# A change to a kernel

A Trainium2 kernel in Tile. Each change is traced through the code before it is run; then its result is given, and at the end why.

## The reference

~~~python
import numpy as np
import jax
import jax.numpy as jnp
def _softmax(x, axis=-1):
    return jax.nn.softmax(x, axis=axis)
def _gelu(x):
    return jax.nn.gelu(x, approximate=True)
def _silu(x):
    return jax.nn.silu(x)
def _sigmoid(x):
    return jax.nn.sigmoid(x)
def _layernorm(x, axis=-1, eps=1e-05):
    m = jnp.mean(x, axis=axis, keepdims=True)
    v = jnp.var(x, axis=axis, keepdims=True)
    return (x - m) / jnp.sqrt(v + eps)
def _scatter_add(tgt, idx, src, axis=0):
    return tgt.at[idx].add(src)
def _segment_sum(src, seg, n):
    return jax.ops.segment_sum(src, seg, n)
kernel_name = 'mk_gnn_preln_d2_gnn_r8_7d0ddf'
def setup_inputs(seed: int=0):
    np.random.seed(seed)
    _w = jnp.asarray
    def _rec_inputs():
        import jax
        import jax.numpy as jnp
        _gk = jax.random.key(seed)
        x = -0.0003019 + 1 * jax.random.normal(jax.random.fold_in(_gk, 1), (1250, 1024), jnp.float32)
        _s = jax.random.randint(jax.random.fold_in(_gk, 2), (20000,), 0, 1250, jnp.int32)
        _d = jax.random.randint(jax.random.fold_in(_gk, 3), (20000,), 0, 1250, jnp.int32)
        _loop = jnp.arange(1250, dtype=jnp.int32)
        src = jnp.concatenate([_s, _d, _loop])
        dst = jnp.concatenate([_d, _s, _loop])
        _o = jnp.argsort(dst, stable=True)
        src = src[_o]
        dst = dst[_o]
        edge_type_2 = jax.random.randint(jax.random.fold_in(_gk, 13), (41250,), 0, 2, jnp.int32)
        return (x, src, dst, edge_type_2)
    x, src, dst, edge_type_2 = _rec_inputs()
    def _L0_gnn_setup():
        import jax, jax.numpy as jnp
        import numpy as np
        D_MODEL = 1024
        D_FF = 286
        NUM_REL = 2
        EPS = 1e-06
        def t5_layer_norm(x, weight):
            var = jnp.mean(jnp.square(x.astype(jnp.float32)), axis=-1, keepdims=True)
            return weight * (x * jax.lax.rsqrt(var + EPS))
        def rgcn_conv(x, edge_index, edge_type, W_rel, W_root, bias):
            N = x.shape[0]
            src, dst = (edge_index[0], edge_index[1])
            h_src = x[src]
            out = x @ W_root + bias
            for r in range(NUM_REL):
                w = (edge_type == r).astype(x.dtype)
                msg = h_src @ W_rel[r] * w[:, None]
                sums = jax.ops.segment_sum(msg, dst, num_segments=N)
                cnt = jax.ops.segment_sum(w, dst, num_segments=N)
                out = out + sums / jnp.maximum(cnt, 1.0)[:, None]
            return out
        key = jax.random.key(seed)
        ks = jax.random.split(key, 8)
        N, E = (2500, 40000)
        hidden_states = jax.random.normal(ks[0], (N, D_MODEL), dtype=jnp.float32)
        edge_index = jax.random.randint(ks[1], (2, E), 0, N, dtype=jnp.int64)
        edge_type = jax.random.randint(ks[2], (E,), 0, NUM_REL, dtype=jnp.int64)
        ln_weight = jnp.ones((D_MODEL,), dtype=jnp.float32)
        W_rel = jax.random.normal(ks[3], (NUM_REL, D_MODEL, D_FF), dtype=jnp.float32) * (1.0 / np.sqrt(D_MODEL))
        W_root = jax.random.normal(ks[4], (D_MODEL, D_FF), dtype=jnp.float32) * (1.0 / np.sqrt(D_MODEL))
        conv_bias = jnp.zeros((D_FF,), dtype=jnp.float32)
        wo_weight = jax.random.normal(ks[5], (D_FF, D_MODEL), dtype=jnp.float32) * (1.0 / np.sqrt(D_FF))
        return {'hidden_states': hidden_states, 'edge_index': edge_index, 'edge_type': edge_type, 'ln_weight': ln_weight, 'W_rel': W_rel, 'W_root': W_root, 'conv_bias': conv_bias, 'wo_weight': wo_weight}
    _L0_gnn_all = _L0_gnn_setup()
    _L0_gnn_in = {k: v for k, v in _L0_gnn_all.items() if k in ('ln_weight', 'W_rel', 'W_root', 'conv_bias', 'wo_weight')}
    del _L0_gnn_all
    def _L1_gnn_setup():
        import jax, jax.numpy as jnp
        import numpy as np
        NEG_SLOPE = 0.1
        EPS = 1e-05
        key = jax.random.key(seed)
        k1, k2, k3, k4, k5 = jax.random.split(key, 5)
        N, E, DIN, DOUT = (1250, 20000, 1024, 1024)
        x = jax.random.normal(k1, (N, DIN), dtype=jnp.float32)
        W = jax.random.normal(k2, (DIN, DOUT), dtype=jnp.float32) * 0.02
        a = jax.random.normal(k3, (1, 2 * DOUT), dtype=jnp.float32) * 0.02
        src = jax.random.randint(k4, (E,), 0, N, dtype=jnp.int64)
        dst = jax.random.randint(k5, (E,), 0, N, dtype=jnp.int64)
        return {'x': x, 'W': W, 'a': a, 'src': src, 'dst': dst}
    _L1_gnn_all = _L1_gnn_setup()
    _L1_gnn_in = {k: v for k, v in _L1_gnn_all.items() if k in ('W', 'a')}
    del _L1_gnn_all
    return {'x': x, 'src': src, 'dst': dst, 'edge_type_2': edge_type_2, 'L0_gnn_ln_weight': _L0_gnn_in['ln_weight'], 'L0_gnn_W_rel': _L0_gnn_in['W_rel'], 'L0_gnn_W_root': _L0_gnn_in['W_root'], 'L0_gnn_conv_bias': _L0_gnn_in['conv_bias'], 'L0_gnn_wo_weight': _L0_gnn_in['wo_weight'], 'L1_gnn_W': _L1_gnn_in['W'], 'L1_gnn_a': _L1_gnn_in['a']}
def reference(x, src, dst, edge_type_2, L0_gnn_ln_weight, L0_gnn_W_rel, L0_gnn_W_root, L0_gnn_conv_bias, L0_gnn_wo_weight, L1_gnn_W, L1_gnn_a):
    import jax
    import jax.numpy as jnp
    def _L0_gnn_ref(hidden_states, edge_index, edge_type, ln_weight, W_rel, W_root, conv_bias, wo_weight):
        import jax, jax.numpy as jnp
        import numpy as np
        D_MODEL = 1024
        D_FF = 286
        NUM_REL = 2
        EPS = 1e-06
        def t5_layer_norm(x, weight):
            var = jnp.mean(jnp.square(x.astype(jnp.float32)), axis=-1, keepdims=True)
            return weight * (x * jax.lax.rsqrt(var + EPS))
        def rgcn_conv(x, edge_index, edge_type, W_rel, W_root, bias):
            N = x.shape[0]
            src, dst = (edge_index[0], edge_index[1])
            h_src = x[src]
            out = x @ W_root + bias
            for r in range(NUM_REL):
                w = (edge_type == r).astype(x.dtype)
                msg = h_src @ W_rel[r] * w[:, None]
                sums = jax.ops.segment_sum(msg, dst, num_segments=N)
                cnt = jax.ops.segment_sum(w, dst, num_segments=N)
                out = out + sums / jnp.maximum(cnt, 1.0)[:, None]
            return out
        norm_x = t5_layer_norm(hidden_states, ln_weight)
        y = jax.nn.elu(rgcn_conv(norm_x, edge_index, edge_type, W_rel, W_root, conv_bias))
        y = y @ wo_weight
        return hidden_states + y
    def _L1_gnn_ref(x, W, a, src, dst):
        import jax, jax.numpy as jnp
        import numpy as np
        NEG_SLOPE = 0.1
        EPS = 1e-05
        N = x.shape[0]
        d = W.shape[1]
        h = x @ W
        a_l, a_r = (a[0, :d], a[0, d:])
        al = h @ a_l
        ar = h @ a_r
        e = jnp.exp(-jax.nn.leaky_relu(al[src] + ar[dst], negative_slope=NEG_SLOPE))
        rowsum = jax.ops.segment_sum(e, src, num_segments=N)
        h_prime = jax.ops.segment_sum(e[:, None] * h[dst], src, num_segments=N)
        h_prime = h_prime / (rowsum[:, None] + EPS)
        return jax.nn.elu(h_prime)
    edge_index = jnp.stack([src, dst])
    h = jnp.maximum(_layernorm(x, axis=-1), 0.0)
    x = x + _L0_gnn_ref(h, edge_index, edge_type_2, L0_gnn_ln_weight, L0_gnn_W_rel, L0_gnn_W_root, L0_gnn_conv_bias, L0_gnn_wo_weight)
    h = jnp.maximum(_layernorm(x, axis=-1), 0.0)
    x = x + _L1_gnn_ref(h, L1_gnn_W, L1_gnn_a, src, dst)
    return x
_drawn_inputs = setup_inputs
def setup_inputs(seed=0):
    import zlib
    import numpy as np
    out = dict(_drawn_inputs(seed))
    spreads = {'L0_gnn_ln_weight': (1.0, 0.2), 'L0_gnn_conv_bias': (0.0, 0.1)}
    factors = {'L1_gnn_a': 8.0}
    for name, (base, spread) in spreads.items():
        noise = np.random.default_rng([zlib.crc32(name.encode()), seed]).standard_normal(out[name].shape)
        drawn = base * np.exp(spread * noise) if base else spread * noise
        out[name] = jnp.asarray(drawn.astype(out[name].dtype))
    for name, factor in factors.items():
        out[name] = (out[name] * factor).astype(out[name].dtype)
    return out
~~~

## The kernel

This version passes the check below. Parts that the changes do not touch are left out, as marked.

~~~python
from contextlib import ExitStack
import concourse.bass as bass
import concourse.tile as tile
from concourse import mybir
from concourse.masks import make_identity
from concourse._compat import with_exitstack
F32 = mybir.dt.float32
F16 = mybir.dt.float16
BF16 = mybir.dt.bfloat16
I32 = mybir.dt.int32
U16 = mybir.dt.uint16
AF = mybir.ActivationFunctionType
ALU = mybir.AluOpType
AX = mybir.AxisListType
PSUM = bass.MemoryType.PSUM
def _bcast_rows(ap, n_part, width, offset=0):
    return bass.AP(tensor=ap.tensor, offset=ap.offset + offset, ap=[[0, n_part], [1, width]])
F32R = mybir.dt.float32r
N = 1250
T = 10
ROWS = [min(128, N - t * 128) for t in range(T)]
PE_ = 125
J = 3
GE = J * PE_
NG = 110
W = 16
NPAD = 1280
def general_arm(tc, out_ctx, x, src, dst, etype, ln_w, w_rel, w_root, conv_bias, wo, w_gat, a_gat, out,
                ident, ones, eps5, eps6, const, wt, xs_full, cnt_raw):
    nc = tc.nc
    ctx = out_ctx
    N, D = x.shape
    E = src.shape[0]
    F = w_root.shape[1]
    P = 125
    T = N // P
    NCH = E // P
    QP = 110
    J = NCH // QP
    U = 8
    KD = D // 128
# ... lines 42 to 45 left out
    xs = [t_[:P] for t_ in xs_full]
    cnt = cnt_raw.bitcast(U16)[:P, :T * 2 * N].rearrange("p (t r n) -> p t r n", t=T, r=2)
    lnw = const.tile([128, KD], F32, name="lnw_g")
    bias = const.tile([P, F], F32, name="bias_g")
    wpool_ctx = ExitStack()
    wo_p = wpool_ctx.enter_context(tc.tile_pool(name="wo_p", bufs=1, side="right"))
    wcat = [w[:, :3 * F] for w in wt]
    wo_sb = wo_p.tile([128, 3, D], F32, name="wo_g")
    with ExitStack() as ec:
        ep = ec.enter_context(tc.tile_pool(name="ep", bufs=1))
# ... lines 56 to 76 left out
        meta = ep.tile([P, NCH + U, 2], F32, name="meta")
# ... lines 78 to 81 left out
        keys = ep.tile([P, T, 2, 128], F16, name="keys")
        nc.gpsimd.iota(keys, pattern=[[P, T], [N, 2], [1, 128]], base=-N, channel_multiplier=0,
                       allow_small_or_imprecise_dtypes=True)
# ... lines 85 to 92 left out
        lo = ep.tile([QP, J], F32, name="lo")
        nc.vector.tensor_reduce(lo, dstf, AX.X, ALU.min)
        nc.vector.tensor_scalar_add(lo, lo, -float(P))
        hi = ep.tile([QP, J], F32, name="hi")
# ... lines 97 to 102 left out
        ends = ep.tile([QP, 2, T, J], F32, name="ends")
# ... lines 104 to 108 left out
        with tc.tile_pool(name="eps", bufs=2, space=PSUM) as eps:
# ... lines 110 to 161 left out
    yh = ctx.enter_context(tc.tile_pool(name="yh", bufs=1))
    ps = ctx.enter_context(tc.tile_pool(name="ps", bufs=2, space=PSUM))
    sm = ctx.enter_context(tc.tile_pool(name="sm", bufs=4))
    def small(name):
        return sm.tile([P, 1], F32, name=name)
# ... lines 167 to 178 left out
        nc.scalar.activation(h, xt, AF.Relu, bias=nmr, scale=rstd)
        return h
    def transposed(work, h, scale):
        hT = work.tile([128, KD, P], F32, name="hT")
        for g in range(KD // 4):
            pt = ps.tile([128, 4, 128], F32, name="tp", bufs=4)
# ... lines 185 to 201 left out
    with tc.tile_pool(name="work1", bufs=1) as work:
# ... lines 203 to 215 left out
        def products(t, kept):
            hT, rms = kept
            py = ps.tile([P, 2, 512], F32, name="mm")
# ... lines 219 to 234 left out
    with tc.tile_pool(name="work2", bufs=1) as work:
# ... lines 236 to 243 left out
                    pt = ps.tile([128, 4, 128], F32, name="tp", bufs=4)
# ... lines 245 to 250 left out
        def means(t, both):
            pm = ps.tile([P, 2, 512], F32, name="mm")
# ... lines 253 to 258 left out
            for r in range(2):
                inv = small("inv")
# ... lines 261 to 271 left out
            pt = ps.tile([128, 4, 128], F32, name="tp", bufs=4)
# ... lines 273 to 277 left out
            po = ps.tile([P, 2, 512], F32, name="mm")
# ... lines 279 to 285 left out
    hs = {}
    n_al = const.tile([P, T], F32, name="n_al")
    n_ar = const.tile([P, T], F32, name="n_ar")
    with tc.tile_pool(name="work3", bufs=1) as work:
        a_sb = work.tile([P, 2, D], F32, name="a_sb", bufs=1)
        nc.scalar.dma_start(a_sb.rearrange("p a d -> p (a d)"), _bcast_rows(a_gat, P, 2 * D))
        def product(t, hT):
            ph = ps.tile([P, 2, 512], F32, name="mm")
# ... lines 294 to 297 left out
            hg = yh.tile([P, D], F32, name=f"h{t}", tag=f"yh{t}")
# ... lines 299 to 306 left out
    with tc.tile_pool(name="work4", bufs=1) as work:
        rows = work.tile([P, T, P], F32, name="rows", bufs=1)
        for g0 in range(0, T, 4):
            n = min(4, T - g0)
            pt = ps.tile([128, 4, 128], F32, name="tp", bufs=4)
# ... lines 312 to 315 left out
        def weights(s, _):
            cols = slice(s * P, (s + 1) * P)
            c = work.tile([P, T, P], F32, name="c")
            nc.vector.tensor_tensor(c, cnt[:, :, 0, cols], cnt[:, :, 1, cols], ALU.add)
            z = work.tile([P, T, P], F32, name="z")
            nc.vector.tensor_tensor(z, rows[:, s:s + 1, :].to_broadcast([P, T, P]),
                                    n_ar[:, :, None].to_broadcast([P, T, P]), ALU.add)
            nc.vector.scalar_tensor_tensor(z, z, 0.1, z, op0=ALU.mult, op1=ALU.min)
            nc.vector.scalar_tensor_tensor(z, c, 1e30, z, op0=ALU.mult, op1=ALU.min)
            nc.scalar.activation(z, z, AF.Exp)
            nc.vector.tensor_mul(c, c, z)
            return c
        def sums(s, c):
            pp = ps.tile([P, 2, 512], F32, name="mm")
            prs = ps.tile([128, 4, 128], F32, name="tp", bufs=4)
            for t in range(T):
                st, sp = t == 0, t == T - 1
                nc.tensor.matmul(prs[:P, 0, 0:1], c[:, t, :], ones[:P], start=st, stop=sp)
                for n in range(2):
                    nc.tensor.matmul(pp[:, n, :], c[:, t, :], hs[t][:, n * 512:(n + 1) * 512],
                                     start=st, stop=sp)
            inv = small("inv")
            nc.vector.tensor_scalar_add(inv, prs[:P, 0, 0:1], 1e-5)
            nc.vector.reciprocal(inv, inv)
            hp = work.tile([P, D], F32, name="hp")
            nc.vector.tensor_scalar(hp, pp.rearrange("p a b -> p (a b)"), inv, None, op0=ALU.mult)
            ex = work.tile([P, D], F32, name="ex")
            nc.vector.tensor_scalar_min(ex, hp, 0.0)
            nc.scalar.activation(ex, ex, AF.Exp)
            nc.vector.scalar_tensor_tensor(ex, ex, -1.0, xs[s], op0=ALU.add, op1=ALU.add)
            nc.vector.scalar_tensor_tensor(ex, hp, 0.0, ex, op0=ALU.max, op1=ALU.add)
# ... lines 347 to 353 stand in the diff
    F = w_root.shape[1]
# ... lines 355 to 360 stand in the diff
    ps = ctx.enter_context(tc.tile_pool(name="ps", bufs=2, space=PSUM))
    sm = ctx.enter_context(tc.tile_pool(name="sm", bufs=4))
    def small(name):
        return sm.tile([128, 1], F32, name=name)
    def bank(name, dtype=F32):
        return ps.tile([128, 4, 128], dtype, name=name, tag="tp", bufs=3)
    def own_bank(name):
        return ps.tile([128, 4, 128], F32, name=name, tag="own", bufs=1)
    def norm_relu(work, xt, n):
# ... lines 370 to 373 left out
        nc.vector.bn_aggr(mv[:n], st[:n])
        rstd = small("rstd")
        nc.scalar.activation(rstd[:n], mv[:n, 1:2], AF.Sqrt, bias=eps5[:n], scale=1.0)
# ... lines 377 to 383 stand in the diff
        hT = work.tile([128, KD, 128], F32, name="hT", bufs=2)
        for g in range(KD // 4):
            pt = bank("tp")
            for i in range(4):
                k = 4 * g + i
                nc.tensor.transpose(pt[:, i, :n], h[:n, k * 128:(k + 1) * 128], ident[:n, :n])
            o = hT[:, 4 * g:4 * g + 4, :n]
            if (g + turn) % 2 == 0:
                nc.scalar.activation(o, pt[:, :, :n], AF.Copy)
            else:
                nc.vector.tensor_copy(o, pt[:, :, :n])
        return hT
# ... lines 396 to 402 stand in the diff
        idle = own_bank("idle")
        for _ in range(12):
            nc.tensor.matmul(idle[:, 0, :], ident, ident, start=True, stop=True)
        loads(0)
        nc.sync.dma_start(rows, edges)
        nc.sync.dma_start(firsts_at, _bcast_rows(firsts, 128, NG))
        loads(1)
        work = c1.enter_context(tc.tile_pool(name="work1", bufs=2))
        c1.enter_context(tc.manual_schedule(
            engines={mybir.EngineType.PE, mybir.EngineType.DVE, mybir.EngineType.Activation}))
        los = {}
        def low_hots(q):
            los[q // 2] = hot.tile([PE_, 128, 2 * J], BF16, name="lo", bufs=2)
# ... lines 416 to 479 left out
                hTs[t] = work.tile([128, KD, 128], F32, name="hT", bufs=2), []
# ... lines 481 to 485 left out
        def scaled(t, g):
            n, (hT, pts) = ROWS[t], hTs[t]
            for i in range(4):
                k = 4 * g + i
                nc.scalar.activation(hT[:, k, :n], pts[g][:, i, :n], AF.Copy, scale=lnw[:, k:k + 1])
        def residual(t):
            n = ROWS[t]
            nc.gpsimd.dma_start(xs[t][:n], hs_.pop(t)[:n], accum_op=ALU.add)
        def first_part(t):
# ... lines 495 to 501 stand in the diff
                y0[:n].rearrange("p (a b) -> p a b", a=2), py[:n, :, F:F + HF], rms[:n],
                bias[:n].rearrange("p (a b) -> p a b", a=2), op0=ALU.mult, op1=ALU.add,
            )
            nc.scalar.activation(yb[:n, 0, :, :F], py[:n, :, :F], AF.Copy, scale=rms[:n])
            nc.gpsimd.memset(yb[:n, 0, :, F:F + 1], 1.0)
        def second_part(t):
            n, py, yb, rms = ROWS[t], pys.pop(t), ybs[t], rmss.pop(t)
            rest = work.tile([128, D], F32, name="rest", tag="rest", bufs=1)[:, :2 * F].rearrange("p (r f) -> p r f", r=2)
# ... lines 510 to 513 left out
        def third_part(t):
            n, rest, yb = ROWS[t], rests_.pop(t), ybs[t]
# ... lines 516 to 526 left out
        nc.vector.scalar_tensor_tensor(keys, block, float(W), d, op0=ALU.mult, op1=ALU.add)
# ... lines 528 to 589 left out
            pys[t] = ps.tile([128, 2, 512], F32, name="mm")
# ... lines 591 to 608 left out
                done = max(done, want)
        for part in (first_part, second_part, third_part):
            part(T - 1)
    wg = wt
# ... lines 613 to 625 stand in the diff
    os2 = [meta[:, 288 * i:288 * i + F] for i in range(2)]
    a_of = [turned("a").rearrange("p k n -> p (k n)") for _ in range(2)]
    def load_weights(k):
        nc.sync.dma_start(w2[k][:, :, :H], w_gat[k * 128:(k + 1) * 128, :].rearrange("p (h c) -> p h c", h=2))
# ... lines 630 to 633 left out
    for (f0, f1), w in zip(FB, wo_of):
        nc.sync.dma_start(w, wo[f0:f1, :])
    for i in range(4):
        nc.sync.dma_start(rest_w[32 * i:32 * i + FR], wo[256:F, :])
    for k in range(2, KD):
# ... lines 639 to 645 stand in the diff
        nc.vector.tensor_tensor(wo4[64:], rest_w[64:], high_w[64:], ALU.subtract)
    def score_column(k, i):
        nc.vector.scalar_tensor_tensor(spare.rearrange("p (h c) -> p h c", h=2), w2[k][:, :, :H], -1.0,
                                       a_of[i].rearrange("p (h c) -> p h c", h=2), op0=ALU.mult,
                                       op1=ALU.mult, accum_out=w2[k][:, i, H:])
    def means(t):
        n = ROWS[t]
        pm = ps.tile([128, 2, 512], F32, name="mm")
# ... lines 654 to 662 left out
        inv = sm.tile([128, 2], F32, name="inv2")
# ... lines 664 to 672 left out
    def elu(t, o):
# ... lines 674 to 679 left out
        high, low = r[:n, 0::2, :FR], r[:n, 1::2, :FR]
# ... lines 681 to 694 left out
    def way_back(t, turned_o):
        n = ROWS[t]
        oT, rT = turned_o
        po = ps.tile([128, 2, 512], F32, name="mm")
        for c in range(2):
            cs = slice(c * 512, (c + 1) * 512)
            for i in range(2):
                nc.tensor.matmul(po[:n, c, :], oT[:, i, :n], wo_of[i][:, cs], start=(i == 0), stop=False)
            nc.tensor.matmul(po[:n, c, :], rT[:, :n], wo4[:, cs], start=False, stop=True)
        return po
# ... lines 705 to 710 stand in the diff
    nc.vector.memset(score, 0.0)
    n_al, n_ar = score[:, 0, :], score[:, 1, :]
    rows = meta[:, D + 2:D + 2 + T * 128].rearrange("p (t n) -> p t n", t=T)
    def three(name):
# ... lines 715 to 728 stand in the diff
        for i, (c0, c1) in enumerate(CUTS):
            o = pp[:n, i, :c1 - c0] if i < 2 else p3[:n, :c1 - c0]
            for k in range(KD):
                nc.tensor.matmul(o, hT[:, k, :n], wg[k][:, c0:c1], start=(k == 0), stop=(k == KD - 1))
        new_h(t)
        hg = hs[t]
# ... lines 735 to 742 stand in the diff
    def weight_sums(k):
        nc.vector.tensor_tensor(t1s[k], w12[k], w11[k], ALU.subtract)
        nc.vector.tensor_tensor(t2s[k], w22[k], t1s[k], ALU.subtract)
        nc.vector.tensor_tensor(t4s[k], w21[k], t2s[k], ALU.subtract)
    def last_weight_sums():
        for k in range(KH):
# ... lines 749 to 762 left out
    def turn_second(i):
# ... lines 764 to 766 left out
        for g in range(2):
            pt = bank("tp")
            p["p2"].append(pt)
            for k in range(4):
                c = 4 * g + k
                nc.tensor.transpose(pt[:, k, :n], h[:n, c * 128:(c + 1) * 128], ident[:n, :n])
        p["s1"], p["s2"] = s12[:, 0], s12[:, 1]
        p["a2"] = turned("a2")
        nc.scalar.activation(p["a2"][:, 4:, :n], p["p2"][1][:, :, :n], AF.Copy)
        nc.vector.tensor_tensor(p["s1"][:, :, :n], p["p2"][0][:, :, :n], p["a2"][:, 4:, :n], ALU.add)
        nc.vector.tensor_tensor(p["s2"], p["s1"], p["a1"][:, :4, :], ALU.subtract)
# ... lines 778 to 784 stand in the diff
        c0, c1 = JS[j]
        for k in range(KH):
            nc.tensor.matmul(o[:a.shape[2], :c1 - c0], a[:, k, :], b[k][:, c0:c1], start=(start and k == 0),
                             stop=(k == KH - 1), skip_group_check=not start)
# ... lines 789 to 823 left out
    def p3(i, j):
# ... lines 825 to 827 left out
        nc.vector.tensor_tensor(o, o, u["z"][:, :u["m"]], ALU.add)
    def row(t):
        pt = bank("tp")
        nc.tensor.transpose(pt[:, 0, :], n_al[:, t:t + 1].to_broadcast([128, 128]), ident)
        nc.vector.tensor_copy(rows[:, t, :], pt[:, 0, :])
# ... lines 833 to 907 stand in the diff
    def turn(t):
        hTs[t] = transposed(work, hs_.pop(t), ROWS[t], 0)
    hs_ = {}
    columns = [(k, i) for k in range(KD) for i in range(2)]
    def some_columns(n):
        for _ in range(n):
            if columns:
                score_column(*columns.pop(0))
    with tc.manual_schedule(
            engines={mybir.EngineType.PE, mybir.EngineType.DVE, mybir.EngineType.Activation}):
# ... lines 918 to 934 left out
    norm(1)
    add_back(T - 2, way_back(T - 2, oTs.pop(T - 2)))
    oTs[T - 1] = turn_back(T - 1, os_.pop(T - 1))
# ... lines 938 to 943 stand in the diff
    add_back(T - 1, way_back(T - 1, oTs.pop(T - 1)))
# ... lines 945 to 956 stand in the diff
    p1(*order[0])
    for (i, j), after in zip(order, order[1:] + [None]):
        p2(i, j)
# ... lines 960 to 966 left out
        if after:
            p1(*after)
            if j == 1:
                turn_second(i + 1)
        p4(i, j)
        p3(i, j)
# ... lines 973 to 990 stand in the diff
    tc: tile.TileContext,
    x: bass.AP,
    src: bass.AP,
    dst: bass.AP,
    etype: bass.AP,
# ... lines 996 to 1007 left out
):
    nc = tc.nc
    D = x.shape[1]
    F = w_root.shape[1]
    KD = D // 128
# ... lines 1013 to 1021 stand in the diff
    def loads(part):
        if part == 0:
            for c in (slice(0, 512), slice(512, D)):
                nc.sync.dma_start(xs[0][:, c], x[:128, c])
        for k in range(1) if part == 0 else range(1, KD):
# ... lines 1027 to 1034 left out
    eps5 = const.tile([128, 1], F32, name="eps5")
    nc.vector.memset(eps5, 1e-5)
    eps6 = const.tile([128, 1], F32, name="eps6")
    nc.vector.memset(eps6, 1e-6)
    ones = const.tile([128, 1], F32, name="ones")
    lnw = const.tile([128, KD], F32, name="lnw")
    nc.scalar.dma_start(lnw, lnw_cols)
    nc.scalar.activation(ones, eps5, AF.Sqrt)
    bias = const.tile([128, F], F32, name="bias")
    ident = const.tile([128, 128], F32, name="ident")
    make_identity(nc, ident)
    n_odd = const.tile([1, 1], I32, name="n_odd")
    meta = const.tile([128, 2376], F32, name="meta")
    parts, at = [], 0
# ... lines 1049 to 1051 left out
    keys = parts[0].rearrange("p (q j) -> p q j", j=J)
    lows = parts[1].bitcast(F16).rearrange("p (q j) -> p q j", j=J)
    hot_ck = parts[2].bitcast(BF16).rearrange("p (q c) -> p q c", c=2 * T)
    iota_lo = parts[3].bitcast(F16).rearrange("p (l j) -> p l j", j=2 * J)
    nc.vector.memset(ones, 1.0)
    iota_key, iota_ck, ck = parts[4].bitcast(F16), parts[5].bitcast(F16), parts[6]
    firsts_at = meta[:, at - NG:at].bitcast(I32)
    nc.gpsimd.iota(iota_key, pattern=[[1, 2 * T * W]], base=0, channel_multiplier=0,
                   allow_small_or_imprecise_dtypes=True)
    nc.gpsimd.iota(iota_lo, pattern=[[1, 128], [0, 2 * J]], base=0, channel_multiplier=0,
                   allow_small_or_imprecise_dtypes=True)
    nc.gpsimd.iota(iota_ck, pattern=[[1, 2 * T]], base=1, channel_multiplier=0,
                   allow_small_or_imprecise_dtypes=True)
# ... lines 1065 to 1075 stand in the diff
        'L0_gnn_conv_bias', 'L0_gnn_wo_weight', 'L1_gnn_W', 'L1_gnn_a']
_OUTS = [((1250, 1024), 'float32')]
def _laid_out(inputs):
    import numpy as _np
# ... lines 1080 to 1087 left out
    }
def kernel(**inputs):
    import numpy as _np
    import concourse.bacc as _bacc
# ... lines 1092 to 1098 stand in the diff
    for name in inputs:
        a = _np.ascontiguousarray(inputs[name])
        arrays[f"in_{name}_dram"] = a
        args.append(nc.dram_tensor(f"in_{name}_dram", a.shape, _mybir.dt.from_np(a.dtype), kind="ExternalInput").ap())
    for i, (shape, dtype) in enumerate(_OUTS):
        dt = _mybir.dt.from_np(_np.dtype(dtype))
        args.append(nc.dram_tensor(f"out_{i}_dram", shape, dt, kind="ExternalOutput").ap())
# ... lines 1106 to 1110 left out
~~~

## The check

Each version is built for the chip and then run in the instruction-level simulator with its race detector on. The run must end, and the outputs must be finite and agree with the reference within bounds. A version can fail by a data race, a semaphore race, a deadlock, NaN or inf, wrong values, a read of memory that it has not written, or a refusal by the build. The simulator fills memory that was never written with NaN and refuses most reads of bytes that still belong to an earlier tile. Tile gives a tile its slot at its first write; tiles of one tag take their slots in the order in which the code first writes them, while other ready work may be reordered; a deadlock over slots is found when the kernel is built.

## Change 1, to the kernel above

~~~diff
--- before.py
+++ after.py
@@ -347,7 +347,7 @@
             nc.sync.dma_start(out[s * P:(s + 1) * P, :], ex)
         in_stages(weights, sums)
 def fast_arm(tc, ctx, edges, firsts, w_root, conv_bias, wo, w_gat, a_gat, out,
-             ident, eps5, eps6, lnw, const, wt, wcat, bias, xs, cnt_raw,
+             ident, eps5, eps6, lnw, const, big, wt, wcat, bias, xs, cnt_raw,
              meta, keys, lows, hot_ck, ck, firsts_at, n_odd, iota_lo, iota_key, iota_ck, loads):
     nc = tc.nc
     D = w_gat.shape[0]
@@ -355,6 +355,7 @@
     KD = D // 128
     HF = F // 2
     FB = [(0, 128), (128, 256)]
+    YW = T * 64 + D // 2 + 1
     cnt = cnt_raw.rearrange("p (h r n) -> p h r n", h=T, r=2)
     cnt_w = cnt_raw.rearrange("p (c n) -> p c n", n=NPAD)
     yh = ctx.enter_context(tc.tile_pool(name="yh", bufs=1))
@@ -377,7 +378,7 @@
         nc.vector.reciprocal(rstd[:n], rstd[:n])
         nmr = small("nmr")
         nc.vector.scalar_tensor_tensor(nmr[:n], mv[:n, 0:1], -1.0, rstd[:n], op0=ALU.mult, op1=ALU.mult)
-        h = work.tile([128, D], F32, name="h")
+        h = work.tile([128, T * 128], F32, name="h")[:, :D]
         nc.scalar.activation(h[:n], xt[:n], AF.Relu, bias=nmr[:n], scale=rstd[:n])
         return h
     def transposed(work, h, n, turn):
@@ -396,7 +397,7 @@
     y0s, ybs = {}, {}
     with ExitStack() as c1:
         hot = c1.enter_context(tc.tile_pool(name="hot", bufs=5))
-        room = [yh.tile([128, F + 3 * (F + 2)], F32, name=f"room{t}", tag=f"yh{t}") for t in (9, 8, 7)]
+        room = [yh.tile([128, YW], F32, name=f"room{t}", tag=f"yh{t}") for t in (9, 8, 7)]
         rows = room[0][:, :3 * NG * J].bitcast(I32).rearrange("p (i q j) -> p i q j", i=3, j=J)
         raw = rows[:PE_]
         first = firsts_at[:PE_]
@@ -495,7 +496,7 @@
             n, py = ROWS[t], pys[t]
             nc.vector.reciprocal(rmss[t][:n], rmss[t][:n])
             rms = rmss[t]
-            y = yh.tile([128, F + 3 * (F + 2)], F32, name=f"y{t}", tag=f"yh{t}")
+            y = yh.tile([128, YW], F32, name=f"y{t}", tag=f"yh{t}")
             y0, yb = y[:, :F], y[:, F:].bitcast(BF16).rearrange("p (s r f) -> p s r f", s=3, r=2)
             y0s[t], ybs[t] = y0, yb
             nc.vector.scalar_tensor_tensor(
@@ -613,13 +614,17 @@
     H = D // 2
     w2 = [w.rearrange("p (h c) -> p h c", h=2) for w in wg]
     work = ctx.enter_context(tc.tile_pool(name="work2", bufs=1))
+    dram = ctx.enter_context(tc.tile_pool(name="dram", bufs=1, space=bass.MemoryType.DRAM))
+    xd = [dram.tile([128, D], F32, name=f"xd{t}") for t in range(T)]
+    one = const.tile([128, 1], F32, name="one")
+    nc.vector.memset(one, 1.0)
     def long_tile(name):
         return work.tile([128, T * 128], F32, name=name, tag="z", bufs=2)
     def turned(name):
         return work.tile([128, KD, 128], F32, name=name, tag="hT", bufs=2)
     wo_of = [long_tile("wo")[:, :D], long_tile("wo")[:, :D]]
     FR = F - 256
-    rest_w = work.tile([128, D], F32, name="rest_w", tag="h")
+    rest_w = work.tile([128, T * 128], F32, name="rest_w", tag="h")[:, :D]
     nc.gpsimd.memset(rest_w, 0.0)
     rests = [meta[:, D + 128 * i:D + 128 * i + 128].rearrange("p (a b) -> p a b", a=4) for i in range(2)]
     nc.gpsimd.memset(meta[:, D:D + 256], 0.0)
@@ -639,7 +644,7 @@
         load_weights(k)
     spare = meta[:, D + 256:D + 256 + D]
     high_w = spare
-    wo4 = work.tile([128, D], F32R, name="wo4")
+    wo4 = work.tile([128, T * 128], F32R, name="wo4")[:, :D]
     def split_rest():
         nc.vector.tensor_scalar(high_w.bitcast(I32), rest_w.bitcast(I32), -4096, None, op0=ALU.bitwise_and)
         nc.vector.tensor_copy(wo4[:64], high_w[:64])
@@ -705,6 +710,7 @@
     def add_back(t, po):
         n = ROWS[t]
         nc.vector.tensor_add(xs[t][:n], xs[t][:n], po[:n].rearrange("p a b -> p (a b)"))
+        nc.sync.dma_start(xd[t][:n], xs[t][:n])
     CUTS = [(0, 342), (342, 684), (684, D + 2)]
     hs = {}
     score = const.tile([128, 2, T], F32, name="score")
@@ -715,14 +721,26 @@
         pp = ps.tile([128, 2, 512], F32, name="mm")
         return pp, bank(name).rearrange("p a b -> p (a b)")
     def new_h(t):
-        hg = yh.tile([128, D + 2], F32, name=f"h{t}", tag=f"yh{t}")
+        hg = big.tile([128, D + 2], F32, name=f"h{t}", tag=f"x{t + 1}") if t % 2 == 0 else long_tile("h")[:, :D + 2]
         hs[t] = hg
         return hg.rearrange("p (h c) -> p h c", h=2)
     def scores(t):
         n = ROWS[t]
         ends = hs[t].rearrange("p (h c) -> p h c", h=2)[:n, :, H]
         nc.vector.tensor_copy(score[:n, :, t], ends)
-        nc.gpsimd.memset(hs[t][:n, H:H + 1], 1.0)
+    CUT = 1.0 - 2.0 ** -13
+    HD = D // 2
+    hhs, parts = {}, []
+    def low(t):
+        return parts[0][:, t * D:t * D + D]
+    def parts_of(t):
+        n = ROWS[t]
+        h = hs.pop(t).rearrange("p (h c) -> p h c", h=2)[:n, :, :H]
+        if t not in hhs:
+            hhs[t] = big.tile([128, D + 2], F32R, name=f"hh{t}", tag=f"x{t}")
+        hh, hl = (v[:n].rearrange("p (h c) -> p h c", h=2) for v in (hhs[t][:, :D], low(t)))
+        nc.scalar.activation(hh, h, AF.Copy, scale=CUT / 4096.0)
+        nc.vector.scalar_tensor_tensor(hl, hh.bitcast(F32), -4096.0, h, op0=ALU.mult, op1=ALU.add)
     def product(t, hT):
         n = ROWS[t]
         pp, p3 = three("p3")
@@ -735,8 +753,16 @@
         nc.scalar.activation(hg[:n, :684].rearrange("p (a b) -> p a b", a=2), pp[:n, :, :342], AF.Copy)
         nc.vector.tensor_copy(hg[:n, 684:], p3[:n, :342])
         scores(t)
-    slots = [cnt[:, s, 0, :D + 2].bitcast(F32) for s in range(T)] + [meta[:, :H + 1], meta[:, H + 1:D + 2]]
-    t1s, t2s, t4s = slots[0:4], slots[4:8], slots[8:12]
+    by_dsts, slots, t1s, t2s, t4s = [], [], [], [], []
+    def new_places():
+        for s in range(T):
+            v = yh.tile([128, YW], F32, name=f"d{s}", tag=f"yh{s}")
+            by_dsts.append(v[:, :T * 64].bitcast(F16))
+            slots.append(v[:, T * 64:])
+        slots.extend([meta[:, :H + 1], meta[:, H + 1:D + 2]])
+        t1s.extend(slots[0:4])
+        t2s.extend(slots[4:8])
+        t4s.extend(slots[8:12])
     KH = KD // 2
     w11, w12 = ([w2[k][:, i, :] for k in range(KH)] for i in range(2))
     w21, w22 = ([w2[KH + k][:, i, :] for k in range(KH)] for i in range(2))
@@ -778,7 +804,9 @@
     def rest_of_pair(i):
         p, n = pairs[i], ROWS[2 * i + 1]
         nc.vector.tensor_tensor(p["a2"][:, :4, :n], p["a1"][:, :4, :n], p["p2"][0][:, :, :n], ALU.subtract)
-        p["s4"] = s4
+        s4 = (big.tile([128, D + 2], F32, name="s4", tag=f"x{2 * i}") if i < T // 2 - 1 else
+              work.tile([128, T * 128], F32, name="s4", tag="h"))
+        p["s4"] = s4[:, :KH * 128].rearrange("p (k n) -> p k n", k=KH)
         nc.vector.tensor_tensor(p["s4"], p["a1"][:, 4:, :], p["s2"], ALU.subtract)
     JS = [(0, 257), (257, H + 1)]
     def seventh(o, a, b, j, start):
@@ -833,75 +861,119 @@
     def by_dst(s):
         tot = cnt[:, s, 0, :]
         nc.vector.tensor_tensor(tot, tot, cnt[:, s, 1, :], ALU.add)
-        nc.sync.dma_start_transpose(cnt[:, s, 1, :].rearrange("p (t n) -> p t n", t=T), tot)
-    zs = {}
-    def weights(s, t0, t1):
-        if s not in zs:
-            zs[s] = long_tile("z").rearrange("p (t n) -> p t n", t=T)
-        c = cnt[:, s, 1, :].rearrange("p (t n) -> p t n", t=T)[:, t0:t1]
-        z = zs[s][:, t0:t1, :]
-        nc.vector.tensor_tensor(z, rows[:, s:s + 1, :].to_broadcast([128, t1 - t0, 128]),
-                                n_ar[:, t0:t1, None].to_broadcast([128, t1 - t0, 128]), ALU.add)
-        nc.vector.scalar_tensor_tensor(z, z, 0.1, z, op0=ALU.mult, op1=ALU.min)
-        nc.vector.scalar_tensor_tensor(z, c, 1e30, z, op0=ALU.mult, op1=ALU.min)
-        nc.scalar.activation(z, z, AF.Exp)
-        nc.vector.tensor_mul(z, c, z)
-    def finish(s, inv, parts):
+        nc.sync.dma_start_transpose(by_dsts[s].rearrange("p (t n) -> p t n", t=T), tot)
+    def place(ap, t0=0):
+        v = ap.rearrange("p (t n) -> p t n", n=128)
+        return t0, t0 + v.shape[1], v
+    def wide(name, tag):
+        return work.tile([128, T * 128], F32R, name=name, tag=tag)
+    sets, early = [{}, {}], []
+    def raw(s):
+        if s < 2:
+            return [place(early[0]), place(slots[s][:, :256], 8)]
+        return [place(slots[0][:, :HD]), place(slots[1][:, :HD], 4), place(slots[2][:, :256], 8)]
+    def tenth(s):
+        if s < 2:
+            return [place(early[1]), place(slots[s][:, 256:HD], 8)]
+        return [place(slots[3][:, :HD]), place(slots[4][:, :HD], 4), place(slots[2][:, 256:HD], 8)]
+    zsum = [bias[:, i * 128:i * 128 + 128] for i in range(2)]
+    def at(form, a, b):
+        for t0, t1, v in form:
+            if t0 <= a and b <= t1:
+                return v[:, a - t0:b - t0]
+    def each(a, b, *forms):
+        ends = sorted({a, b} | {e for f in forms for t in f for e in t[:2] if a < e < b})
+        for t0, t1 in zip(ends, ends[1:]):
+            yield t0, t1, [at(f, t0, t1) for f in forms]
+    def add_scores(s, a=0, b=T):
+        for t0, t1, (z,) in each(a, b, raw(s)):
+            nc.vector.tensor_tensor(z, rows[:, s:s + 1, :].to_broadcast([128, t1 - t0, 128]),
+                                    n_ar[:, t0:t1, None].to_broadcast([128, t1 - t0, 128]), ALU.add)
+    def take_tenth(s, a=0, b=T):
+        for t0, t1, (z, y) in each(a, b, raw(s), tenth(s)):
+            nc.scalar.activation(y, z, AF.Copy, scale=0.1)
+    def leaky(s, a=0, b=T):
+        for t0, t1, (z, y) in each(a, b, raw(s), tenth(s)):
+            nc.vector.tensor_tensor(z, z, y, ALU.min)
+    def exps(s, a=0, b=T):
+        for t0, t1, (z,) in each(a, b, raw(s)):
+            nc.scalar.activation(z, z, AF.Exp)
+    def times_counts(s, a=0, b=T):
+        for t0, t1, (z, c) in each(a, b, raw(s), [(0, T, by_dsts[s].rearrange("p (t n) -> p t n", t=T))]):
+            nc.vector.scalar_tensor_tensor(z, z, 3e38, c, op0=ALU.min, op1=ALU.mult)
+    def sum_weights(s, first=True, rest=True):
+        z, y = raw(s), by_dsts[s].bitcast(F32).rearrange("p (t n) -> p t n", n=128)
+        add = nc.gpsimd.tensor_add
+        if first:
+            add(y[:, :4], *((at(z, 0, 4), at(z, 4, 8)) if s < 2 else (z[0][2], z[1][2])))
+            add(y[:, :2], y[:, :2], y[:, 2:4])
+        if rest:
+            add(y[:, :2], y[:, :2], at(z, 8, 10))
+            add(zsum[s % 2], y[:, 0], y[:, 1])
+    def high_parts(s, a=0, b=T):
+        for t0, t1, (z, h) in each(a, b, raw(s), sets[s % 2]["h"]):
+            nc.scalar.activation(h, z, AF.Copy, scale=CUT)
+    def low_parts(s, a=0, b=T):
+        for t0, t1, (z, h, l) in each(a, b, raw(s), sets[s % 2]["h"], sets[s % 2]["l"]):
+            nc.vector.tensor_tensor(l, z, h.bitcast(F32), ALU.subtract)
+    def differences(s, a=0, b=T):
+        for t0, t1, (h, l, m) in each(a, b, *(sets[s % 2][i] for i in "hlm")):
+            nc.vector.scalar_tensor_tensor(m, l.bitcast(F32), -4096.0, h.bitcast(F32), op0=ALU.mult, op1=ALU.add)
+    def third_form(engine, t):
+        n = ROWS[t]
+        engine.tensor_tensor(hms[t][:n, :D], low(t)[:n].bitcast(F32), hhs[t][:n, :D].bitcast(F32), ALU.subtract)
+    sums_of = {}
+    def open_block(s, c, banks=None):
+        if banks is None:
+            p = ps.tile([128, 2, 512], F32, name="mm")
+            banks = p[:, 0, :], p[:, 1, :]
+        sums_of[s, c] = banks
+    def load_rest(s, c):
+        n, x = ROWS[s], buffers(s, c)[2]
+        nc.sync.dma_start(x[:n], xd[s][:n, c * HD:c * HD + HD])
+    def multiply(s, c, forms, a=0, b=T):
+        n, banks = ROWS[s], sums_of[s, c]
+        for t in range(a, b):
+            k = ROWS[t]
+            for f in forms:
+                h = low(t) if f == "l" else (hhs if f == "h" else hms)[t]
+                nc.tensor.matmul(banks[f == "m"][:n], at(sets[s % 2][f], t, t + 1)[:k, 0, :n],
+                                 h[:k, c * HD:c * HD + HD], start=(t == 0 and f in "hm"),
+                                 stop=(t == T - 1 and f in "lm"), skip_group_check=True)
+    rowsums, invs = {}, {}
+    def sum_rows(s):
+        rowsums[s] = own_bank("rowsum")
+        nc.tensor.matmul(rowsums[s][:ROWS[s], 0, 0:1], zsum[s % 2][:, :ROWS[s]], one, start=True, stop=True)
+    def inverse(s):
         n = ROWS[s]
-        low, high = wt[s % 2], wt[2 + s % 2]
-        for p, c0, c1 in parts:
-            shape = dict(a=p.shape[1]) if len(p.shape) == 3 else None
-            lo, hi = low[:n, c0:c1], high[:n, c0:c1]
-            if shape:
-                lo, hi = (v.rearrange("p (a b) -> p a b", **shape) for v in (lo, hi))
-            nc.vector.tensor_scalar(lo, p, inv[:n], 0.0, op0=ALU.mult, op1=ALU.min)
-            nc.scalar.activation(hi, p, AF.Relu, scale=inv[:n])
-        lo, hi = low[:n, :D + 1], high[:n, :D + 1]
-        low, high = (v[:n].rearrange("p (h c) -> p h c", h=2)[:, :, :H] for v in (low, high))
-        nc.scalar.activation(lo, lo, AF.Exp)
-        nc.gpsimd.tensor_add(high, high, xs[s][:n].rearrange("p (h c) -> p h c", h=2))
-        nc.vector.scalar_tensor_tensor(lo, lo, -1.0, hi, op0=ALU.add, op1=ALU.add)
-        nc.sync.dma_start(out[s * 128:s * 128 + n, :].rearrange("p (h c) -> p h c", h=2), low)
-    def finish_last(s, inv, p, h0, h1, c0, c1):
+        invs[s] = inv = small("inv")
+        nc.vector.tensor_scalar_add(inv[:n], rowsums.pop(s)[:n, 0, 0:1], 1e-5)
+        nc.vector.reciprocal(inv[:n], inv[:n])
+    def buffers(s, c):
+        return ends[3 * c:3 * c + 3]
+    def first_sum(s, c):
         n = ROWS[s]
-        lo, hi, x = (w[:n].rearrange("p (h c) -> p h c", h=2)[:, h0:h1, c0:c1]
-                     for w in (wt[s % 2], wt[2 + s % 2], xs[s]))
-        nc.vector.tensor_scalar(hi, p, inv[:n], 0.0, op0=ALU.mult, op1=ALU.max)
-        nc.scalar.activation(lo, p, AF.Exp, scale=inv[:n])
-        nc.vector.tensor_add(hi, hi, x)
-        nc.vector.scalar_tensor_tensor(lo, lo, 1.0, hi, op0=ALU.min, op1=ALU.add)
-        nc.sync.dma_start(out[s * 128:s * 128 + n, :].rearrange("p (h c) -> p h c", h=2)[:, h0:h1, c0:c1], lo)
-    def sums(s):
+        nc.scalar.activation(buffers(s, c)[0][:n], sums_of[s, c][0][:n], AF.Copy, scale=4097.0)
+    def join(s, c):
         n = ROWS[s]
-        z = zs.pop(s)
-        def inverse(rowsum):
-            inv = small("inv")
-            nc.vector.tensor_scalar_add(inv[:n], rowsum, 1e-5)
-            nc.vector.reciprocal(inv[:n], inv[:n])
-            return inv
-        if s < T - 1:
-            pp, p3 = three("p3")
-            for t in range(T):
-                for i, (c0, c1) in enumerate(CUTS):
-                    c1 = min(c1, D + 1)
-                    o = pp[:n, i, :c1 - c0] if i < 2 else p3[:n, :c1 - c0]
-                    nc.tensor.matmul(o, z[:ROWS[t], t, :n], hs[t][:ROWS[t], c0:c1], start=(t == 0),
-                                     stop=(t == T - 1))
-            finish(s, inverse(pp[:n, 1, H - 342:H - 341]), [(pp[:n, :, :342], 0, 684), (p3[:n, :341], 684, D + 1)])
+        r = buffers(s, c)[0][:n]
+        nc.vector.tensor_add(r, r, sums_of.pop((s, c))[1][:n])
+    def elu_parts(s, c, quick=False):
+        n = ROWS[s]
+        r, e, x = (v[:n] for v in buffers(s, c))
+        nc.gpsimd.tensor_scalar_add(x, x, -1.0)
+        nc.scalar.activation(e, r, AF.Exp, scale=invs[s][:n])
+        if quick:
+            nc.vector.tensor_scalar(r, r, invs[s][:n], 0.0, op0=ALU.mult, op1=ALU.max)
+            nc.vector.tensor_add(r, r, x)
         else:
-            nc.gpsimd.tensor_scalar_add(xs[s][:n], xs[s][:n], -1.0)
-            QH = 448
-            for i, (h0, h1, c0, c1) in enumerate([(1, 2, 0, QH), (0, 1, 0, QH), (0, 2, QH, H)]):
-                p = bank("p3").rearrange("p a b -> p (a b)")
-                o = p[:n, :QH + 1] if i == 0 else p[:n, :(h1 - h0) * (c1 - c0)]
-                for t in range(T):
-                    h = hs[t][:ROWS[t]]
-                    cols = h[:, H:H + 1 + QH] if i == 0 else h.rearrange("p (h c) -> p h c", h=2)[:, h0:h1, c0:c1]
-                    nc.tensor.matmul(o, z[:ROWS[t], t, :n], cols, start=(t == 0), stop=(t == T - 1))
-                if i == 0:
-                    inv = inverse(o[:, 0:1])
-                    o = o[:, 1:]
-                finish_last(s, inv, o.rearrange("p (h c) -> p h c", h=h1 - h0), h0, h1, c0, c1)
+            nc.scalar.activation(r, r, AF.Relu, scale=invs[s][:n])
+            nc.gpsimd.tensor_add(r, r, x)
+    def put_out(s, c):
+        n = ROWS[s]
+        r, e, x = (v[:n] for v in buffers(s, c))
+        nc.vector.scalar_tensor_tensor(e, e, 1.0, r, op0=ALU.min, op1=ALU.add)
+        nc.sync.dma_start(out[s * 128:s * 128 + n, c * HD:c * HD + HD], e)
     os_, oTs, hTs = {}, {}, {}
     def norm(t):
         hs_[t] = norm_relu(work, xs[t], ROWS[t])
@@ -938,6 +1010,7 @@
     turn(1)
     norm(2)
     with tc.issue_after(copied[T - 1]):
+        new_places()
         for s in range(T):
             by_dst(s)
     product(0, hTs.pop(0))
@@ -945,12 +1018,16 @@
     with tc.issue_after(copied[T - 1]):
         for k in range(KH):
             weight_sums(k)
-    s12 = work.tile([128, 2, KH, 128], F32, name="s12", tag="wo4")
-    s4 = long_tile("s4")[:, :KH * 128].rearrange("p (k n) -> p k n", k=KH)
+    s12 = work.tile([128, T * 128], F32, name="s12", tag="wo4")[:, :D].rearrange("p (i k n) -> p i k n", i=2, k=KH)
+    parts.append(big.tile([128, T * NPAD], F32R, name="parts", tag="cnt"))
+    for i, f in enumerate("lh"):
+        sets[0][f] = [place(parts[0][:, T * D + i * T * 128:T * D + (i + 1) * T * 128])]
     turn_first(1)
     norm(3)
     product(1, hTs.pop(1))
     last_weight_sums()
+    for t in range(2):
+        parts_of(t)
     turn_second(1)
     rest_of_pair(1)
     order = [(i, j) for i in range(1, T // 2) for j in range(2)]
@@ -973,18 +1050,116 @@
         if j == 1:
             if after:
                 rest_of_pair(i + 1)
-            for t in (2 * i, 2 * i + 1):
-                scores(t)
-            for t in range(0 if i == 1 else 2 * i, 2 * i + 2):
-                row(t)
+            if after:
+                for t in (2 * i, 2 * i + 1):
+                    scores(t)
+                    parts_of(t)
+                for t in range(0 if i == 1 else 2 * i, 2 * i + 2):
+                    row(t)
             if i == T // 2 - 2:
-                weights(0, 0, T - 2)
-    weights(0, T - 2, T)
-    weights(1, 0, T)
-    for s in range(T):
-        if s >= 1 and s + 1 < T:
-            weights(s + 1, 0, T)
-        sums(s)
+                early += [big.tile([128, D + 2], F32, name="early", tag="x8")[:, :D], long_tile("early")[:, :D]]
+                for s in range(2):
+                    add_scores(s, 0, T - 2)
+                    take_tenth(s, 0, T - 2)
+                    leaky(s, 0, T - 2)
+                    exps(s, 0, T - 2)
+                    times_counts(s, 0, T - 2)
+                    sum_weights(s, rest=False)
+                    if s == 0:
+                        high_parts(s, 0, T - 2)
+                        low_parts(s, 0, T - 2)
+    ends = [slots[i][:, :HD] for i in range(5, 9)] + [meta[:, i * HD:i * HD + HD] for i in range(2)]
+    hms = {k: big.tile([128, D + 2], F32R, name=f"hm{k}", tag=f"w{k}") for k in range(T - 2)}
+    A, B = T - 2, T
+    with tc.manual_schedule(
+            engines={mybir.EngineType.PE, mybir.EngineType.DVE, mybir.EngineType.Activation}):
+        for t in range(4):
+            third_form(nc.gpsimd, t)
+        for c in range(2):
+            open_block(0, c)
+            load_rest(0, c)
+        multiply(0, 0, "hl", 0, A)
+        for t in (A, A + 1):
+            scores(t)
+        hhs[A] = work.tile([128, KD * 128], F32R, name="hh8", tag="hT", bufs=2)
+        parts_of(A)
+        hhs[A + 1] = big.tile([128, D + 2], F32R, name="hh9", tag="x9")
+        parts_of(A + 1)
+        sets[1]["h"], sets[1]["l"] = [place(wide("zh", "wo4"))], [place(wide("zl", "h"))]
+        high_parts(1, 0, A)
+        low_parts(1, 0, A)
+        for t in (A, A + 1):
+            row(t)
+        multiply(0, 1, "hl", 0, A)
+        for s in range(2):
+            add_scores(s, A, B)
+            take_tenth(s, A, B)
+        for s in range(2):
+            leaky(s, A, B)
+            exps(s, A, B)
+        for s in range(2):
+            times_counts(s, A, B)
+            sum_weights(s, first=False)
+            high_parts(s, A, B)
+        for i in (1, 0):
+            sets[i]["m"] = [place(work.tile([128, T * 128], F32R, name="zm", tag="z", bufs=2))]
+        for s in range(2):
+            low_parts(s, A, B)
+        hms[A] = work.tile([128, KD * 128], F32R, name="hm8", tag="hT", bufs=2)
+        hms[A + 1] = big.tile([128, D + 2], F32R, name="hm9", tag="x8")
+        differences(0)
+        for t in range(4, T):
+            third_form(nc.vector, t)
+        pair = [bank("tp").rearrange("p a b -> p (a b)") for _ in range(2)]
+        open_block(1, 0, pair)
+        multiply(1, 0, "hl", 0, A)
+        for s, c in ((0, 0), (0, 1), (1, 0)):
+            multiply(s, c, "hl", A, B)
+        first_sum(0, 0)
+        multiply(0, 0, "m")
+        sum_rows(0)
+        for s in range(T):
+            if s:
+                if s + 1 < T:
+                    high_parts(s + 1)
+                if s > 1:
+                    open_block(s, 0)
+                join(s - 1, 1)
+                elu_parts(s - 1, 1)
+                if s + 1 < T:
+                    low_parts(s + 1)
+                    differences(s + 1)
+                put_out(s - 1, 1)
+            if s + 2 < T:
+                add_scores(s + 2)
+                take_tenth(s + 2)
+            if s:
+                load_rest(s, 0)
+                if s > 1:
+                    multiply(s, 0, "hl")
+                first_sum(s, 0)
+                multiply(s, 0, "m")
+                sum_rows(s)
+                open_block(s, 1)
+                load_rest(s, 1)
+                multiply(s, 1, "hl")
+            else:
+                differences(1)
+            join(s, 0)
+            inverse(s)
+            elu_parts(s, 0)
+            if s + 2 < T:
+                leaky(s + 2)
+                exps(s + 2)
+            put_out(s, 0)
+            if s + 2 < T:
+                times_counts(s + 2)
+                sum_weights(s + 2)
+            first_sum(s, 1)
+            multiply(s, 1, "m")
+        join(T - 1, 1)
+        elu_parts(T - 1, 1, quick=True)
+        put_out(T - 1, 1)
 @with_exitstack
 def gnn_kernel(
     ctx: ExitStack,
@@ -1013,9 +1188,11 @@
     assert x.shape[0] == N and NG * GE == src.shape[0] and F % 2 == 0
     const = ctx.enter_context(tc.tile_pool(name="const", bufs=1))
     big = ctx.enter_context(tc.tile_pool(name="big", bufs=1))
-    xs = [big.tile([128, D], F32, name=f"x{t}", tag=f"x{t}") for t in range(T)]
-    cnt_raw = big.tile([128, 2 * T * NPAD], F16, name="cnt")
-    wt = [big.tile([128, D + 2], F32, name=f"w{k}") for k in range(KD)]
+    def large_tiles():
+        return ([big.tile([128, D + 2], F32, name=f"x{t}", tag=f"x{t}")[:, :D] for t in range(T)],
+                big.tile([128, 2 * T * NPAD], F16, name="cnt", tag="cnt"),
+                [big.tile([128, D + 2], F32, name=f"w{k}", tag=f"w{k}") for k in range(KD)])
+    xs, cnt_raw, wt = large_tiles()
     wcat = [w[:, :3 * F].rearrange("p (r f) -> p r f", r=2) for w in wt]
     def load_x(t):
         nc.sync.dma_start(xs[t][:ROWS[t]], x[t * 128:t * 128 + ROWS[t], :])
@@ -1065,11 +1242,12 @@
     nc.gpsimd.memset(cnt_raw.rearrange("p (c n) -> p c n", n=NPAD)[:, :, N:], 0.0)
     with ExitStack() as arm:
         fast_arm(tc, arm, edges, firsts, w_root, conv_bias, wo, w_gat, a_gat, out, ident, eps5, eps6, lnw, const,
-                 wt, wcat, bias, xs, cnt_raw, meta, keys, lows, hot_ck, ck, firsts_at, n_odd, iota_lo, iota_key, iota_ck,
+                 big, wt, wcat, bias, xs, cnt_raw, meta, keys, lows, hot_ck, ck, firsts_at, n_odd, iota_lo, iota_key, iota_ck,
                  loads)
     odd = nc.values_load(n_odd, min_val=0, max_val=8192)
     with tc.If(odd > 0):
         with ExitStack() as arm:
+            xs, cnt_raw, wt = large_tiles()
             general_arm(tc, arm, x, src, dst, etype, ln_w, w_rel, w_root, conv_bias, wo, w_gat, a_gat, out,
                         ident, ones, eps5, eps6, const, [w[:, :D] for w in wt], xs, cnt_raw)
 _INS = ['x', 'src', 'dst', 'edge_type_2', 'L0_gnn_ln_weight', 'L0_gnn_W_rel', 'L0_gnn_W_root',
@@ -1092,7 +1270,8 @@
     import concourse.tile as _tile
     from concourse import mybir as _mybir
     from concourse.bass_utils import run_bass_kernel_spmd as _run
-    nc = _bacc.Bacc("TRN2", target_bir_lowering=False, num_devices=1)
+    nc = _bacc.Bacc("TRN2", target_bir_lowering=False, num_devices=1,
+                      dynamic_dma_scratch_size=8192)
     inputs = {name: _np.asarray(inputs[name]) for name in _INS}
     inputs.update(_laid_out(inputs))
     arrays, args = {}, []
~~~

### Trace

Step 1, the hunks in order.
- `fast_arm` takes `big`; `YW = 640+512+1 = 1153`.
- `h`, `rest_w` and `wo4` become 1280 words wide, sliced to D.
- `room` and `y{t}` become YW wide, on tags `yh{t}`.
- New DRAM tiles `xd`, a const `one`, and a store in `add_back`.
- `new_h` moves to tags `x{t+1}` (even t) or `z` (odd t). `parts_of` splits h into `hh` (tag `x{t}`) and `low` (tag `cnt`).
- `new_places` puts counts and `slots` in `yh{s}`; `s4` moves to `x{2i}` or `h`.
- `weights`, `finish` and `sums` are replaced by piecewise weights and three F32R products.
- The tail becomes a manual schedule. `large_tiles` runs again in the If. The DMA scratch is 8192.

Step 2, YW. With F=286, `y[:, F:]` is 867 words, or 1734 BF16 values, and 1734/6 = 289 per row. The old width gave 864 words and 288. Columns 0..286 are written and both widths hold them. Rows start at multiples of 578 bytes, which suits 2-byte elements. `rows` needs 990 words of 1153. Other uses of `yb` are left out.

Step 3, the x tags. Does a tile take a slot whose old data is still needed? h0 sits on x1; `norm(1)` and the store to `xd[1]` come before `product(0)`. `parts_of(0)` reads h0 before `parts_of(1)` writes hh1 into x1. h2 sits on x3, and `parts_of(2)` precedes hh3. `s4` for i=1 sits on x2, and hh2 is written only after that pair's `p3`. h8 on x9 is read by `parts_of(A)` before hh9. x8 carries xs[8], then `early`, then hm9; `rest_of_pair(4)` precedes `early`, so x8 has been normalised, and the readers of `early` finish before `third_form(nc.vector, 9)`. The exact place of `norm(2i+1)` against the first write of h(2i) is left out.

Step 4, tag `z` with two slots. Order: two `wo`, then h1, h3, h5, h7, `early` and h9. At i=3, j=1 `parts_of(7)` frees h7 before `early`, so h9 and `early` can coexist. Both are read out before either `zm`: `parts_of(9)` ends h9 and `leaky(1)` ends `early[1]`. The reversed loop `for i in (1, 0)` only fixes creation order; both slots are free. Tag `hT` holds hh8 and hm8 after pair 4's operands. `wo4` passes from s12 to zh, and `h` from s4 to zl.

Step 5, the `cnt` tag. 2·10·1280 F16 values are 51200 bytes, and `parts` is 12800 words, also 51200. Low parts take 10·1024 words and l and h take 1280 each, 12800 exactly. The transposes of `by_dst` are the last readers of the counts there, and they write `by_dsts`, so `parts` can follow. `new_places` runs before `by_dst` and `weight_sums`, so every list is filled first.

Step 6, `slots`. Each has 513 words. For s<2, `raw(s)` is `early[0]` (t 0..7) plus `slots[s][:, :256]` (t 8, 9). Does s=1 overwrite s=0? For s=0 the high and low parts are taken inside the same trip, before s=1's `add_scores`. Columns t 8, 9 are touched only after all pairs, when t1s is dead. For s≥2 the raw pieces are slots 0, 1 and half of 2; tenth is 3, 4 and the other half. `ends` uses slots 5..8 and meta[:1024], while `rows` begins at 1026. No overlap.

Step 7, does `sum_weights` destroy counts still needed? `y` is the F16 counts seen as 640 words. `y[:, :4]` covers 512 words, that is halves 0..1023, t 0..7. For s<2 the first call follows `times_counts(s, 0, 8)`; t 8, 9 lie in word group 4 and are not written. The later `times_counts(s, 8, 10)` finds them intact. The final sum goes to `bias`, 286 words against 256 needed, after the last bias reader. Two halves alternate by s%2, and `sum_rows(s)` precedes the refill for s+2.

Step 8, unwritten rows. Last block n is 98. `multiply` slices both operands to `k = ROWS[t]`, and hh, low and hm are written on that many rows. `zsum` is used on all 128 partitions: `score` is memset, the count padding columns are memset to zero, so those weights are finite times zero. Nothing there is unwritten.

Step 9, arithmetic. S = zh·hh + zl·hl, M = (zh − 4096 zl)(hl − hh). 4097·S + M expands to 4096 zh·hh + zh·hl + 4096 zl·hh + zl·hl, which is (zh+zl)(4096 hh+hl). The code has 4097.0, −4096 in `differences`, and low minus hh in `third_form`. `tenth` and min give the leaky form on negated scores. `min(z, 3e38)*c` yields zero where the count is zero. The tail gives max(r,0)+x−1+min(exp(r),1), the elu plus residual; `e` is computed before `r` is overwritten.

Step 10, PSUM. mm takes 4 banks, tp 3, own 1. Blocks (0,0) and (0,1) hold both mm tiles and (1,0) uses two tp banks, after `row(8)` and `row(9)`. (1,1) gets the mm tile freed by `join(0,0)`; (2,0) gets the one freed by `join(0,1)`; (2,1) gets the one freed by `join(1,1)`, emitted before `multiply(2,0)`. At s=9 the pattern is the same. Start is only at t=0 on h or m; l follows h in bank 0 with start false. The Trainium skill's PSUM page says a first matmul clears a whole bank's bits on its quadrants, and bank 0 and bank 1 hold one group each, so no group erases another. `rowsum` is read by `inverse(s)` before `sum_rows(s+1)`.

Step 11, reuse of `sets`. At trip s, `high_parts(s+1)` overwrites set (s−1)%2, whose last product `multiply(s-1, 1, "m")` was emitted in trip s−1. `differences(1)` at s=0 and `differences(s+1)` afterwards precede their m products. Splits at 4 and 8 fall inside every form. Buffers: `load_rest(s, 1)` follows `elu_parts(s-1, 1)`, and `first_sum(s, 1)` follows `put_out(s-1, 1)`.

Step 12, legality and names. GpSimd operands are all SBUF. F32R operands are written as F32R by their producers. DMA transposes take F16 into SBUF with the former shape. `raw` was a view earlier and becomes a function later; the early printed uses are past. `ends` inside `scores` and `each` is local. Growth of a few KiB stands against the smaller scratch; the whole total cannot be formed. Does the If arm read stale x? The fast arm already changed xs in place, so that arm had to reload; its lines are left out.

Step 13, weighing. No printed line yields a fault. The riskiest new access is the F32 sum over the count bytes, closed by the 512-word bound of step 7; next is the x-tag rotation, closed as far as printed by step 3. Left-out pair code and space remain open. A pass is the forecast.

Verdict before the run: it passes the check (chance of passing: 77 in 100).

### Result

The version passed the check. It also gave the right result on a Trainium2 chip.

## Why change 1 passed

A near version gave wrong values:

~~~text
output 0 (1250, 1024): relative error 3.014e-01 (under 2e-2 is asked for); farthest at (65, 158): 6.952304840087891 for -3.6382343769073486
~~~

From that version to this one:

~~~diff
--- before.py
+++ after.py
@@ -902,14 +902,13 @@
         for t0, t1, (z, c) in each(a, b, raw(s), [(0, T, by_dsts[s].rearrange("p (t n) -> p t n", t=T))]):
             nc.vector.scalar_tensor_tensor(z, z, 3e38, c, op0=ALU.min, op1=ALU.mult)
-    def sum_weights(s):
+    def sum_weights(s, first=True, rest=True):
         z, y = raw(s), by_dsts[s].bitcast(F32).rearrange("p (t n) -> p t n", n=128)
         add = nc.gpsimd.tensor_add
-        if s < 2:
-            add(y[:, :4], at(z, 0, 4), at(z, 4, 8))
-        else:
-            add(y[:, :4], z[0][2], z[1][2])
-        add(y[:, :2], y[:, :2], y[:, 2:4])
-        add(y[:, :2], y[:, :2], at(z, 8, 10))
-        add(zsum[s % 2], y[:, 0], y[:, 1])
+        if first:
+            add(y[:, :4], *((at(z, 0, 4), at(z, 4, 8)) if s < 2 else (z[0][2], z[1][2])))
+            add(y[:, :2], y[:, :2], y[:, 2:4])
+        if rest:
+            add(y[:, :2], y[:, :2], at(z, 8, 10))
+            add(zsum[s % 2], y[:, 0], y[:, 1])
     def high_parts(s, a=0, b=T):
         for t0, t1, (z, h) in each(a, b, raw(s), sets[s % 2]["h"]):
@@ -930,4 +929,5 @@
             banks = p[:, 0, :], p[:, 1, :]
         sums_of[s, c] = banks
+    def load_rest(s, c):
         n, x = ROWS[s], buffers(s, c)[2]
         nc.sync.dma_start(x[:n], xd[s][:n, c * HD:c * HD + HD])
@@ -1065,4 +1065,5 @@
                     exps(s, 0, T - 2)
                     times_counts(s, 0, T - 2)
+                    sum_weights(s, rest=False)
                     if s == 0:
                         high_parts(s, 0, T - 2)
@@ -1077,4 +1078,5 @@
         for c in range(2):
             open_block(0, c)
+            load_rest(0, c)
         multiply(0, 0, "hl", 0, A)
         for t in (A, A + 1):
@@ -1098,5 +1100,5 @@
         for s in range(2):
             times_counts(s, A, B)
-            sum_weights(s)
+            sum_weights(s, first=False)
             high_parts(s, A, B)
         for i in (1, 0):
@@ -1133,4 +1135,5 @@
                 take_tenth(s + 2)
             if s:
+                load_rest(s, 0)
                 if s > 1:
                     multiply(s, 0, "hl")
@@ -1139,4 +1142,5 @@
                 sum_rows(s)
                 open_block(s, 1)
+                load_rest(s, 1)
                 multiply(s, 1, "hl")
             else:
~~~

The easiest break is sharing between blocks 0 and 1. `raw(0)` and `raw(1)` both hold t 0..7 in `early[0]`, so block 1's `add_scores` overwrites block 0's weights. Here `sum_weights(s, rest=False)` adds up those eight tiles inside the same trip, first.

`buffers(0, 0)` and `buffers(1, 0)` are also the same three pieces of `ends`. Here `load_rest(1, 0)` runs in trip s=1, after `elu_parts(0, 0)` and `put_out(0, 0)`.

The near version broke both. Its whole `sum_weights(0)` ran after block 1 had refilled `early[0]`, so block 0 was divided by partly foreign sums. Its `open_block` held the DMA, so `open_block(1, 0, pair)` put `xd[1]` where `elu_parts(0, 0)` wanted `xd[0]`; block 1 then had 1 subtracted twice in its left half.

The reported place (65, 158) lies in block 0, left half, where both faults act. The flip from -3.638 to 6.952 is likely the wrong residual; no run separates the two. Tile orders dependent accesses to the same bytes as written, so a load written too early gives finite wrong values, with no race.

The trace in hindsight. The forecast was right. Steps 6 and 11 come nearest to deciding it. Step 6 saw that block 0's high and low parts precede block 1's `add_scores`, but it left out the row sum, the third reader of `early[0]`. Step 11 followed the `ends` buffers for c=1 only and never set `load_rest(1, 0)` against `elu_parts(0, 0)`, so the trace closes the real risks only partly. Steps 2, 3, 12 and 13 left open the uses of `yb`, the place of `norm(2i+1)`, the If arm and the space total. The pass settles that the build fits; whether the check's inputs enter the If arm is not printed.

To carry over. When a pipeline's first two blocks share scratch or a staging buffer, list every reader of the first block's data, row sums and residual loads included, and check that each stands before the second block's first write. Moving a DMA inside a helper that opens an accumulator can place that write too early.
